# A change to a kernel

A Trainium2 kernel in Tile for eight cores. Each change is traced through the code before it is run; then its result is given, and at the end why.

## The inputs

From the reference program:

~~~python
kernel_name = 'mk_perceiver_d1_seqx_r4_5e67eb'
~~~

The reference program's inputs, by name, type and shape, before any split over the cores:

~~~text
x: bfloat16 [1, 128, 256]
ctx_1024: bfloat16 [1, 12544, 256]
L0_xattn_Wq: bfloat16 [256, 1024]
L0_xattn_Wk: bfloat16 [256, 1024]
L0_xattn_Wv: bfloat16 [256, 1024]
L0_xattn_Wo: bfloat16 [1024, 256]
L0_attn_W_qkv: bfloat16 [768, 256]
L0_attn_proj: bfloat16 [16, 16, 128]
L0_attn_W_out: bfloat16 [256, 256]
L0_attn_b_out: bfloat16 [256]
L0_ffn_gate_w: bfloat16 [16, 256]
L0_ffn_w1: bfloat16 [16, 256, 1024]
L0_ffn_w2: bfloat16 [16, 1024, 256]
~~~

## The kernel

This version passes the check below. Parts that the changes do not touch are left out, as marked.

~~~python
import concourse.bass as bass
from concourse import mybir
BF = mybir.dt.bfloat16
F32 = mybir.dt.float32
ALU = mybir.AluOpType
ACT = mybir.ActivationFunctionType
ENG = mybir.EngineType
MESH = ("core_a", "core_b", "hbm")
GROUPS = [list(range(8))]
NT = 12
E1 = 65
SAFE = (70.0 / 0.125) ** 2
def input_shard_spec():
    return {
        "L0_attn_proj": (MESH, None, None),
        "L0_ffn_w1": (MESH, None, None),
        "L0_ffn_w2": (MESH, None, None),
    }
def kernel(tc, ins, outs):
    nc = tc.nc
    x_d = ins["x"]
    ctx_d = ins["ctx_1024"]
    out_d = outs[0]
    pid = nc.partition_id()
    with tc.sbuf_pool(name="const", bufs=1) as cp, tc.sbuf_pool(name="work", bufs=1) as wp:
        x_sb = cp.tile([128, 256], BF, name="x_sb")
        nc.sync.dma_start(out=x_sb[:], in_=x_d[0])
        nc.scalar.preload_act_table_set("natural_log_exp_and_others")
        ctx_sb = cp.tile([128, NT + 1, 256], BF, name="ctx_sb")
        wq_sb = cp.tile([128, 4, 64], BF, name="wq_sb")
        wko = cp.tile([128, 4, 64], BF, name="wko")
        wk_sb = cp.tile([128, 2, 1024], BF, name="wk_sb")
        wv_sb = cp.tile([128, 2, 1024], BF, name="wv_sb")
        wk_src = ins["L0_xattn_Wk"].rearrange("(c p) n -> p c n", p=128)
        wv_src = ins["L0_xattn_Wv"].rearrange("(c p) n -> p c n", p=128)
        def load_ctx(eng, t, n, row):
            eng.dma_start(out=ctx_sb[:, t:t + n, :],
                          in_=ctx_d[0, bass.ds(row, 128 * n), :].rearrange("(t p) d -> p t d", p=128))
# ... lines 39 to 47 left out
        eps = cp.tile([128, 1], F32, name="eps")
        nc.vector.memset(eps[:], 1e-5)
        lneps = cp.tile([128, 1], F32, name="lneps")
        nc.vector.memset(lneps[:], -18.420680743952367)
        warm = cp.tile([128, 512], BF, name="warm")
        nc.vector.memset(warm[:], 0.0)
        ones = cp.tile([128, 128], BF, name="ones")
        nc.vector.memset(ones[:], 1.0)
        n2 = cp.tile([128, NT + 1], F32, name="n2")
        sc = cp.tile([128, NT + 1], F32, name="sc")
        qn_all = cp.tile([128, 8, 1], F32, name="qn_all")
        fl_all = cp.tile([128, 8, 1], F32, name="fl_all")
        flag = cp.tile([1, 1], mybir.dt.int32, name="flag")
        ident = cp.tile([128, 128], BF, name="ident")
# ... lines 62 to 64 left out
        v_sb = cp.tile([128, NT, 2, 8, E1], BF, name="v_sb")
        nc.vector.memset(v_sb[:, :, :, :, 64:65], 1.0)
        kT = cp.tile([128, 2, 4, NT * 128], BF, name="kT")
        q_x = cp.tile([128, 2, 256], BF, name="q_x")
        wkx = cp.tile([128, 2, 2, 128], BF, name="wkx")
        wvx = cp.tile([128, 2, 2, 128], BF, name="wvx")
        vx_sb = cp.tile([128, 4, E1], BF, name="vx_sb")
        nc.vector.memset(vx_sb[:, :, 64:65], 1.0)
        xfull = cp.tile([128, 2, 8, E1], BF, name="xfull")
        wqk16 = cp.tile([16, 4, 256], BF, name="wqk16")
        wvg = cp.tile([48, 256], BF, name="wvg")
        proj_sb = cp.tile([16, 2, 128], BF, name="proj_sb")
        wout_sb = cp.tile([128, 2, 256], BF, name="wout_sb")
        bout_sb = cp.tile([1, 256], BF, name="bout_sb")
        boutT = cp.tile([128, 2, 1], BF, name="boutT")
        wo_sb = cp.tile([128, 8, 256], BF, name="wo_sb")
        w1_sb = cp.tile([128, 2, 2, 1024], BF, name="w1_sb")
        w2_sb = cp.tile([128, 2, 8, 256], BF, name="w2_sb")
        tri = cp.tile([128, 128], BF, name="tri")
        iota_e = cp.tile([128, 16], mybir.dt.uint32, name="iota_e")
        eoff = cp.tile([1, 16], BF, name="eoff")
        ones_row = cp.tile([1, 128], BF, name="ones_row")
        slot = cp.tile([128, 16, 32], F32, name="slot")
        slotT = cp.tile([64, 8], F32, name="slotT")
        slot_own = cp.tile([128, 2, 10], F32, name="slot_own")
        v1 = cp.tile([128, 2, 17], BF, name="v1")
        eo = cp.tile([64, 256], BF, name="eo")
        eo_all = cp.tile([64, 8, 256], BF, name="eo_all")
        def own_cols(w, i, n):
            return w[:].rearrange("p c (h f) -> p c h f", h=2)[:, :, :, bass.ds(i * n, n)]
        def late_loads(after):
            for w in (wqk16, wk_sb, wv_sb):
# ... lines 97 to 122 left out
        def late_constants():
# ... lines 124 to 126 left out
            nc.gpsimd.iota(iota_e[:], pattern=[[1, 16]], base=0, channel_multiplier=0)
            nc.gpsimd.iota(eoff[:], pattern=[[128, 16]], base=0, channel_multiplier=0, allow_small_or_imprecise_dtypes=True)
            nc.gpsimd.memset(ones_row[:], 1.0)
            nc.gpsimd.memset(slot[:], -1.0)
            nc.gpsimd.iota(slot[:, :, 0:10], pattern=[[128, 16], [1, 10]], base=1, channel_multiplier=0,
                           allow_small_or_imprecise_dtypes=True)
            nc.gpsimd.tensor_copy(out=slot_own[:], in_=slot[:, bass.ds(pid * 2, 2), 0:10])
            nc.gpsimd.memset(eo_all[:], 0.0)
            nc.gpsimd.memset(slotT[:], -1.0)
            for e in range(2):
                nc.gpsimd.iota(slotT[32 * e:32 * e + 10, :], pattern=[[256, 8]], base=128 * e + 1, channel_multiplier=1,
                               allow_small_or_imprecise_dtypes=True)
        def rstd_of(src, name, st=None):
            if st is None:
                st = wp.tile([128, 6], F32, name=name + "_st", tag=name + "_st")
                nc.vector.bn_stats(out=st[:], in_=src)
            mv = wp.tile([128, 2], F32, name=name + "_mv", tag=name + "_mv")
            nc.vector.bn_aggr(out=mv[:], in_=st[:])
            lnv = wp.tile([128, 1], F32, name=name + "_ln", tag=name + "_ln")
            nc.scalar.activation(out=lnv[:], in_=mv[:, 1:2], func=ACT.Ln, bias=eps[:])
            rstd = wp.tile([128, 1], F32, name=name + "_rs", tag=name + "_rs")
            nc.scalar.activation(out=rstd[:], in_=lnv[:], func=ACT.Exp, scale=-0.5)
            return mv, rstd, lnv
        ctxT = cp.tile([128, 2, (NT + 1) * 128], BF, name="ctxT")
        q_all = [cp.tile([128, 8, 128], BF, name=f"q_all{h}") for h in range(2)]
        wall = cp.tile([128, 2, 544], BF, name="wall")
        gateT = cp.tile([128, 2, 16], BF, name="gateT")
        woutT = cp.tile([128, 2, 256], BF, name="woutT")
        wgT = cp.tile([128, 2, 16], BF, name="wgT")
        bg = cp.tile([1, 16], BF, name="bg")
        recv = [wp.tile([128, 8, E1], BF, name=f"recv{h}") for h in range(2)]
        part = [wp.tile([128, 8, E1], BF, name=f"part{h}") for h in range(2)]
        o_sb = wp.tile([128, 2, 64], BF, name="o_sb")
        oT = wp.tile([128, 128], BF, name="oT")
        oT_all = wp.tile([128, 8, 128], BF, name="oT_all")
        def exchange(dst, src, **kw):
            with tc.collective(replica_groups=GROUPS, shared_outs=[dst], sems=1) as cc:
                inc = cc.remote_dma_broadcast_einops(dst, src, remote_sem=cc.sems[0], **kw)
                cc.wait_inc(cc.sems[0], inc, acquire=[dst])
        with tc.psum_pool(name="pa", bufs=1) as pa, tc.manual_schedule(engines={ENG.PE, ENG.DVE, ENG.Activation, ENG.Pool, ENG.SP}):
            with tc.psum_pool(name="ps", bufs=1) as ps:
                def dummy(n):
                    wps = pa.tile([128, 512], F32, name="wps", tag="u", bufs=2)
                    for _ in range(n):
                        nc.tensor.matmul(wps[:], lhsT=warm[:, 0:128], rhs=warm[:], start=True, stop=True)
                def ctx_transpose(t0, n, act=False, tag="u"):
                    ct_ps = pa.tile([128, 2, 512], BF, name="ct_ps", tag=tag, bufs=2 if tag == "u" else 1)
                    for j in range(n):
                        for c in range(2):
                            nc.tensor.transpose(ct_ps[:, c, 128 * j:128 * j + 128], ctx_sb[:, t0 + j, 128 * c:128 * c + 128], ident[:])
                    if act:
                        nc.scalar.copy(out=ctxT[:, :, 128 * t0:128 * (t0 + n)], in_=ct_ps[:, :, 0:128 * n])
                    else:
                        nc.vector.tensor_copy(out=ctxT[:, :, 128 * t0:128 * (t0 + n)], in_=ct_ps[:, :, 0:128 * n])
                def evacuate(dst, src, act):
                    if act:
                        nc.scalar.copy(out=dst, in_=src)
                    else:
                        nc.vector.tensor_copy(out=dst, in_=src)
                def k_cols(i, h):
                    return lambda c: wk_sb[:, c, 512 * h + 128 * i:512 * h + 128 * i + 128]
                def k_pair(i, h, g):
                    k_ps = ps.tile([128, 2, 512], F32, name="kk_ps", tag="S", bufs=2)
                    for j in range(2):
                        for c in range(2):
                            nc.tensor.matmul(k_ps[:, j, :], lhsT=k_cols(i + j, h)(c), rhs=ctxT[:, c, 512 * g:512 * g + 512],
                                             start=c == 0, stop=c == 1)
                    for j in range(2):
                        evacuate(kT[:, h, i + j, 512 * g:512 * g + 512], k_ps[:, j, :], j == 0)
                def k_unit(i, h, g, act):
                    k_ps = pa.tile([128, 512], F32, name="k_ps", tag="u", bufs=2)
                    for c in range(2):
                        nc.tensor.matmul(k_ps[:], lhsT=k_cols(i, h)(c), rhs=ctxT[:, c, 512 * g:512 * g + 512], start=c == 0, stop=c == 1)
                    evacuate(kT[:, h, i, 512 * g:512 * g + 512], k_ps[:], act)
                def v_unit(t, h, act):
                    v_ps = pa.tile([128, 512], F32, name="v_ps", tag="u", bufs=2)
                    for c in range(2):
                        nc.tensor.matmul(v_ps[:], lhsT=ctxT[:, c, 128 * t:128 * t + 128], rhs=wv_sb[:, c, 512 * h:512 * h + 512],
                                         start=c == 0, stop=c == 1)
                    evacuate(v_sb[:, t, h, :, 0:64], v_ps[:].rearrange("p (r d) -> p r d", r=8), act)
                k_units = [(i, h, g) for h in range(2) for g in range(NT // 4) for i in range(4)][4:]
                v_units = [(t, h) for h in range(2) for t in range(NT)]
                def next_k(act=False):
                    if k_units:
                        k_unit(*k_units.pop(0), act)
                def next_v(act=False):
                    if v_units:
                        v_unit(*v_units.pop(0), act)
                def norms(t0, t1):
                    for t in range(t0, t1):
                        nsq = wp.tile([128, 256], BF, name="nsq", tag="nsq", bufs=2)
                        nc.scalar.activation(out=nsq[:], in_=ctx_sb[:, t, :], func=ACT.Square, accum_out=n2[:, t:t + 1])
                ok = wp.tile([128, NT + 1], F32, name="ok")
                qm2 = wp.tile([128, 1], F32, name="qm2")
                def scales(t0, t1):
                    nc.vector.tensor_scalar(out=ok[:, t0:t1], in0=n2[:, t0:t1], scalar1=qm2[:], scalar2=SAFE, op0=ALU.mult, op1=ALU.is_lt)
                    nc.vector.tensor_scalar(out=sc[:, t0:t1], in0=ok[:, t0:t1], scalar1=0.125, scalar2=None, op0=ALU.mult)
                mv, rstd, _ = rstd_of(x_sb[:], "ln1")
                xn = wp.tile([128, 256], BF, name="xn")
                nc.vector.tensor_scalar(out=xn[:], in0=x_sb[:], scalar1=mv[:, 0:1], scalar2=rstd[:], op0=ALU.subtract, op1=ALU.mult)
                dummy(7)
                tp = pa.tile([128, 2, 128], BF, name="tp", tag="acc0")
                for c in range(2):
                    nc.tensor.transpose(tp[:, c, :], xn[:].rearrange("p (k c) -> p c k", c=2)[:, c, :], ident[:])
                xnT = wp.tile([128, 2, 128], BF, name="xnT")
                nc.vector.tensor_copy(out=xnT[:], in_=tp[:])
                dummy(2)
                q_ps = pa.tile([128, 2, 128], F32, name="q_ps", tag="acc0")
# ... lines 235 to 239 left out
                q_own = wp.tile([128, 2, 128], BF, name="q_own")
                nc.vector.tensor_copy(out=q_own[:], in_=q_ps[:])
                norms(0, 2)
                ctx_transpose(0, 2, True)
                wkt_ps = pa.tile([128, 2, 128], BF, name="wkt_ps", tag="acc1")
                for c in range(2):
                    nc.tensor.transpose(wkt_ps[:, c, :], wko[:, 2 * c:2 * c + 2, :].rearrange("p h d -> p (h d)"), ident[:])
                wkT = wp.tile([128, 2, 128], BF, name="wkT")
                nc.vector.tensor_copy(out=wkT[:], in_=wkt_ps[:])
                ctx_transpose(2, 2)
                qt_own = wp.tile([128, 2, 2, 128], BF, name="qt_own")
                sq = wp.tile([128, 2, 2, 128], BF, name="sq")
                qt_ps = [pa.tile([128, 2, 128], F32, name="qt_ps", tag=f"acc{h}") for h in range(2)]
                for h in range(2):
                    for c in range(2):
                        nc.tensor.matmul(qt_ps[h][:, c, :], lhsT=wkT[64 * h:64 * h + 64, c, :],
                                         rhs=q_own[64 * h:64 * h + 64, h, :], start=True, stop=True)
                    nc.scalar.activation(out=sq[:, h], in_=qt_ps[h][:], func=ACT.Square)
                k_pair(0, 0, 0)
                qn_ps = pa.tile([128, 2, 128], F32, name="qn_ps", tag="u", bufs=2)
                for c in range(2):
                    nc.tensor.matmul(qn_ps[:], lhsT=ones[:], rhs=sq[:, :, c, :], start=c == 0, stop=c == 1)
                qn = wp.tile([128, 1], F32, name="qn")
                nc.vector.tensor_reduce(out=qn[:], in_=qn_ps[:].rearrange("p h l -> p (h l)"), axis=mybir.AxisListType.X, op=ALU.max)
                norms(2, 4)
                k_pair(2, 0, 0)
                with tc.collective(replica_groups=GROUPS, shared_outs=[q_all[0][:], q_all[1][:], qn_all[:]], sems=3) as cc:
                    incs = [cc.remote_dma_broadcast_einops(q_all[h][:], q_own[:, h, :], remote_sem=cc.sems[h], repeat="R p f -> S p R f")
                            for h in range(2)]
                    incs.append(cc.remote_dma_broadcast_einops(qn_all[:], qn[:], remote_sem=cc.sems[2], repeat="R p f -> S p R f"))
                    for i, t in enumerate((q_all[0], q_all[1], qn_all)):
                        cc.wait_inc(cc.sems[i], incs[i], acquire=[t[:]])
                late_loads(q_all[1][0:1, 0, 0:1])
                late_constants()
                next_v()
                nc.vector.tensor_reduce(out=qm2[:], in_=qn_all[:].rearrange("p r f -> p (r f)"), axis=mybir.AxisListType.X, op=ALU.max)
                scales(0, 4)
                for h in range(2):
                    nc.vector.tensor_copy(out=qt_own[:, h], in_=qt_ps[h][:])
                wqc = wp.tile([16, 4, 256], BF, name="wqc")
                wvc = wp.tile([48, 256], BF, name="wvc")
                sm = wp.tile([48, 6], F32, name="sm")
                wc = wp.tile([48, 6], F32, name="wc")
                def prep0():
                    nc.vector.tensor_reduce(out=sm[:, 4:5], in_=wvg[:], axis=mybir.AxisListType.X, op=ALU.add)
                    for i in range(4):
                        nc.vector.tensor_reduce(out=sm[0:16, i:i + 1], in_=wqk16[:, i, :], axis=mybir.AxisListType.X, op=ALU.add)
                    nc.vector.tensor_scalar(out=wc[0:16, 0:4], in0=sm[0:16, 0:4], scalar1=1.0 / 256, scalar2=None, op0=ALU.mult)
                    nc.vector.tensor_scalar(out=wc[:, 4:5], in0=sm[:, 4:5], scalar1=1.0 / 256, scalar2=None, op0=ALU.mult)
                    for i in range(4):
                        nc.gpsimd.tensor_scalar(out=wqc[:, i, :], in0=wqk16[:, i, :], scalar1=wc[0:16, i:i + 1], scalar2=None, op0=ALU.subtract)
                    nc.gpsimd.tensor_scalar(out=wvc[:], in0=wvg[:], scalar1=wc[:, 4:5], scalar2=None, op0=ALU.subtract)
                def av(acc, t, h, p_sb):
                    for r in range(8):
                        o = 512 * (r % 2) + 128 * (r // 2)
                        nc.tensor.matmul(acc[r // 4][:, (r % 4) * E1:(r % 4 + 1) * E1], lhsT=p_sb[:, o:o + 128],
                                         rhs=v_sb[:, t, h, r, :], start=(t == 0 and r % 4 == 0), stop=(t == NT - 1),
                                         skip_group_check=True)
                def score(t, h, split=False):
                    p_sb = wp.tile([128, 1024], BF, name="p_sb", tag="p_sb", bufs=5)
                    s_ps = ps.tile([128, 2, 512], F32, name="s_ps", tag="S", bufs=2)
                    banks = [s_ps[:, g, :] for g in range(2)]
                    for r in range(8):
                        i, g = divmod(r, 2)
                        nc.tensor.matmul(banks[g][:, 128 * i:128 * i + 128], lhsT=kT[64 * g:64 * g + 64, h, i, 128 * t:128 * t + 128],
                                         rhs=q_all[h][64 * g:64 * g + 64, r, :], start=True, stop=True, skip_group_check=True)
                    if split:
                        for g in range(2):
                            nc.scalar.activation(out=p_sb[:, 512 * g:512 * g + 512], in_=banks[g], func=ACT.Exp, scale=sc[:, t:t + 1])
                    else:
                        nc.scalar.activation(out=p_sb[:], in_=s_ps[:].rearrange("p a b -> p (a b)"), func=ACT.Exp, scale=sc[:, t:t + 1])
                    return p_sb
                def extra_kv():
                    vx_ps = pa.tile([128, 256], F32, name="vx_ps", tag="u", bufs=2)
                    for c in range(2):
                        nc.tensor.matmul(vx_ps[:], lhsT=ctxT[:, c, 128 * NT:128 * NT + 128], rhs=wvx[:, c].rearrange("p h f -> p (h f)"),
                                         start=c == 0, stop=c == 1)
                    nc.vector.tensor_copy(out=vx_sb[:, :, 0:64], in_=vx_ps[:].rearrange("p (h d) -> p h d", h=4))
                    kx_ps = pa.tile([128, 2, 128], F32, name="kx_ps", tag="u", bufs=2)
                    for h in range(2):
                        for c in range(2):
                            nc.tensor.matmul(kx_ps[:, h, :], lhsT=wkx[:, c, h, :], rhs=ctxT[:, c, 128 * NT:128 * NT + 128], start=c == 0, stop=c == 1)
                    kx = wp.tile([128, 2, 128], BF, name="kx")
                    nc.vector.tensor_copy(out=kx[:], in_=kx_ps[:])
                    return kx
                def extra_scores(kx):
                    sx_ps = pa.tile([128, 2, 2, 128], F32, name="sx_ps", tag="u", bufs=2)
                    for h in range(2):
                        nc.tensor.matmul(sx_ps[:, h], lhsT=kx[:, h, :], rhs=q_x[:, h, :], start=True, stop=True)
                    px = wp.tile([128, 2, 2, 128], BF, name="px")
                    nc.scalar.activation(out=px[:].rearrange("p h r l -> p (h r l)"), in_=sx_ps[:].rearrange("p h r l -> p (h r l)"), func=ACT.Exp,
                                         scale=sc[:, NT:NT + 1])
                    return px
                def extra_av(px):
                    ax_ps = pa.tile([128, 2, 2, E1], F32, name="ax_ps", tag="u", bufs=2)
                    for h in range(2):
                        for r in range(2):
                            nc.tensor.matmul(ax_ps[:, h, r, :], lhsT=px[:, h, r, :], rhs=vx_sb[:, 2 * h + r, :], start=True, stop=True)
                    nc.vector.tensor_copy(out=xfull[:, :, bass.ds(quad * 2, 2), :], in_=ax_ps[:])
                def normalise(h, o):
                    rden = wp.tile([128, 1], F32, name="rden", tag="rden", bufs=2)
                    nc.vector.reciprocal(out=rden[:], in_=o[:, 64:65])
                    nc.vector.tensor_scalar(out=o_sb[:, h, :], in0=o[:, 0:64], scalar1=rden[:], scalar2=None, op0=ALU.mult)
                def merge(h):
                    o_ps = pa.tile([128, E1], F32, name="o_ps", tag="u", bufs=2)
                    for r in range(8):
                        nc.tensor.matmul(o_ps[:], lhsT=ident[:], rhs=recv[h][:, r, :], start=r == 0, stop=r == 7)
                    normalise(h, o_ps[:])
                def safety_flag():
                    okr = wp.tile([128, 1], BF, name="okr")
                    nc.vector.tensor_reduce(out=okr[:], in_=fl_all[:].rearrange("p r f -> p (r f)"), axis=mybir.AxisListType.X, op=ALU.min)
                    fl_ps = pa.tile([1, 1], F32, name="fl_ps", tag="u", bufs=2)
                    nc.tensor.matmul(fl_ps[:], lhsT=okr[:], rhs=ones[:, 0:1], start=True, stop=True)
                    nc.vector.tensor_scalar(out=flag[:], in0=fl_ps[:], scalar1=127.5, scalar2=None, op0=ALU.is_lt)
                def head_out(h):
                    w = slice(64 * h, 64 * h + 64)
                    ot_ps = pa.tile([128, 128], BF, name="ot_ps", tag="u", bufs=2)
                    if h == 0:
                        nc.tensor.transpose(ot_ps[0:64, :], o_sb[:, 0, :], ident[:])
                    else:
                        nc.tensor.transpose(ot_ps[:], o_sb[:].rearrange("p h d -> p (h d)"), ident[:])
                    nc.vector.tensor_copy(out=oT[w, :], in_=ot_ps[w, :])
                    exchange(oT_all[w], oT[w, :], repeat="R p f -> S p R f")
                def flush(h, acc):
                    for b in range(2):
                        dst = part[h][:, 4 * b:4 * b + 4, :]
                        src = acc[b][:].rearrange("p (r e) -> p r e", r=4)
                        if h == 0:
                            nc.vector.tensor_tensor(out=dst, in0=src, in1=xfull[:, 0, 4 * b:4 * b + 4, :], op=ALU.add)
                        elif b == 0:
                            nc.vector.tensor_copy(out=dst, in_=src)
                        else:
                            nc.scalar.copy(out=dst, in_=src)
                    exchange(recv[h][:], part[h][:], rearrange="R p S f -> S p R f")
                accs = [[pa.tile([128, 4 * E1], F32, name=f"acc{b}", tag=f"acc{b}") for b in range(2)], None]
                pend = []
                for i in range(NT):
                    h, t = divmod(2 * i, NT)
                    p_sb = [score(t, h), score(t + 1, h, i == NT - 1)]
                    if i == NT // 2 + 1:
                        accs[1] = [pa.tile([128, 4 * E1], F32, name=f"accb{b}", tag="acc%d" % b) for b in range(2)]
                    if i == NT - 1:
                        for b in range(2):
                            nc.tensor.matmul(accs[1][b][:], lhsT=ident[:], rhs=xfull[:, 1, 4 * b:4 * b + 4, :].rearrange("p r e -> p (r e)"),
                                             start=False, stop=False, skip_group_check=True)
                    if i == 0:
                        ctx_transpose(4, 4, tag="acc0")
                        ctx_transpose(8, 4, tag="acc0")
                        ctx_transpose(12, 1, tag="acc1")
                    units = "k" * (2 if i < 10 else 0) + "v" * (1 if i == NT - 1 else 2)
                    units = {"kkvv": "vkvk"}.get(units, units)
                    n = 0
                    for u in units[:2]:
                        next_k() if u == "k" else next_v()
                        n += 1
                    for a in pend:
                        av(accs[a[1]], *a)
                    if i == NT // 2:
                        flush(0, accs[0])
                    pend = [(t, h, p_sb[0]), (t + 1, h, p_sb[1])]
                    for u in units[2:]:
                        next_k() if u == "k" else next_v()
                    for t0, t1 in {1: [(4, 6)], 2: [(6, 8), (12, 13)], 3: [(8, 10)], 4: [(10, 12)]}.get(i + 1, []):
                        norms(t0, t1)
                    if i == 3:
                        kx = extra_kv()
                    if i == 4:
                        px = extra_scores(kx)
                    if i == 5:
                        extra_av(px)
                    for t0, t1 in {0: [(4, 6)], 1: [(6, 8), (12, 13)], 2: [(8, 10)], 3: [(10, 12)]}.get(i, []):
                        scales(t0, t1)
                    if i == 3:
                        okm = wp.tile([128, 1], F32, name="okm")
                        nc.vector.tensor_reduce(out=okm[:], in_=ok[:], axis=mybir.AxisListType.X, op=ALU.min)
                        exchange(fl_all[:], okm[:], repeat="R p f -> S p R f")
                    if i == 7:
                        prep0()
                    if i == 8:
                        merge(0)
                    if i == 9:
                        head_out(0)
                    if i == 10:
                        safety_flag()
                assert not v_units and not k_units, (v_units, k_units)
                for a in pend:
                    av(accs[1], *a)
                flush(1, accs[1])
            with tc.psum_pool(name="pt", bufs=1) as pt:
                d_ps = pt.tile([128, 512], F32, name="d_ps")
                warming = [True]
                def dummy(n, w=512):
                    for _ in range(n if warming[0] else 0):
                        nc.tensor.matmul(d_ps[:, 0:w], lhsT=warm[:, 0:128], rhs=warm[:, 0:w], start=True, stop=True)
                def project():
                    for r in range(8):
                        y_mm(oT_all[:, r, :], wo_sb[:, r, :], stop=r == 7)
                y_ps = pa.tile([128, 256], F32, name="y_ps", tag="acc1")
                def y_mm(lhsT, rhs, start=False, stop=False):
                    nc.tensor.matmul(y_ps[:], lhsT=lhsT, rhs=rhs, start=start, stop=stop, skip_group_check=True)
                def prep1(s):
                    wf_ps = pt.tile([128, 2, 2, 128], F32, name="wf_ps", tag="kq"[s])
                    for c in range(2):
                        for h in range(2):
                            nc.tensor.matmul(wf_ps[:, c, h, :], lhsT=wqc[:, 2 * s + h, 128 * c:128 * c + 128],
                                             rhs=proj_sb[:, h, :], start=True, stop=True)
                    o = 288 if s == 0 else 0
                    nc.scalar.copy(out=wall[:, :, o:o + 256], in_=wf_ps[:].rearrange("p c h f -> p c (h f)"))
                def prep2():
                    wt_ps = pt.tile([128, 2, 512], BF, name="wt_ps", tag="lg")
                    for c in range(2):
                        nc.tensor.transpose(wt_ps[:, c, 0:48], wvc[:, 128 * c:128 * c + 128], ident[0:48, 0:48])
                        for k in range(2):
                            nc.tensor.transpose(wt_ps[:, c, 128 + 128 * k:256 + 128 * k], wout_sb[:, k, 128 * c:128 * c + 128], ident[:])
                    nc.scalar.copy(out=wall[:, :, 256:288], in_=wt_ps[:, :, 0:32])
                    nc.scalar.copy(out=gateT[:], in_=wt_ps[:, :, 32:48])
                    nc.scalar.copy(out=woutT[:], in_=wt_ps[:, :, 128:384])
                def prep3():
                    wg_ps = pt.tile([128, 3, 16], F32, name="wg_ps", tag="k")
                    for ci in range(2):
                        for co in range(2):
                            nc.tensor.matmul(wg_ps[:, ci, :], lhsT=wout_sb[:, co, 128 * ci:128 * ci + 128], rhs=gateT[:, co, :],
                                             start=co == 0, stop=co == 1)
                    for co in range(2):
                        nc.tensor.matmul(wg_ps[0:1, 2, :], lhsT=boutT[:, co, :], rhs=gateT[:, co, :], start=co == 0, stop=co == 1)
                    nc.scalar.copy(out=wgT[:], in_=wg_ps[:, 0:2, :])
                    nc.scalar.copy(out=bg[:], in_=wg_ps[0:1, 2, :])
                def finish_layers():
                    xb = wp.tile([128, 256], BF, name="xb", tag="xb")
                    nc.vector.tensor_copy(out=xb[:], in_=y_ps[:])
                    t1_ps = pa.tile([128, 2, 128], BF, name="t1_ps", tag="acc0")
# ... lines 471 to 474 left out
                    ez = wp.tile([128, 1], F32, name="ez", tag="ez")
                    nc.scalar.activation(out=ez[:], in_=lnv1[:], func=ACT.Exp, scale=0.5, bias=lneps[:])
                    xbT = wp.tile([128, 2, 128], BF, name="xbT", tag="xbT")
                    nc.vector.tensor_copy(out=xbT[:], in_=t1_ps[:])
                    hb = wp.tile([128, 1], F32, name="hb", tag="hb")
                    nc.vector.tensor_scalar(out=hb[:], in0=lnv1[:], scalar1=0.5, scalar2=None, op0=ALU.mult)
                    q_ps = pt.tile([128, 256], F32, name="q_ps", tag="q")
                    for c in range(2):
                        nc.tensor.matmul(q_ps[:], lhsT=xbT[:, c, :], rhs=wall[:, c, 288:544], start=c == 0, stop=c == 1)
                    k_ps = pt.tile([128, 288], F32, name="k_ps", tag="k")
                    for c in range(2):
                        nc.tensor.matmul(k_ps[:], lhsT=xbT[:, c, :], rhs=wall[:, c, 0:288], start=c == 0, stop=c == 1)
                    lg_ps = pt.tile([128, 16], F32, name="lg_ps", tag="lg")
                    for c in range(2):
                        nc.tensor.matmul(lg_ps[:], lhsT=xbT[:, c, :], rhs=gateT[:, c, :], start=c == 0, stop=False, skip_group_check=True)
                    nc.tensor.matmul(lg_ps[:], lhsT=ones_row[:], rhs=bg[:], start=False, stop=False, skip_group_check=True)
                    y_mm(ones_row[:], bout_sb[:])
                    dummy(8, 256)
                    km = wp.tile([128, 256], F32, name="km", tag="km")
                    qm = wp.tile([128, 256], F32, name="qm", tag="qm")
                    ke = wp.tile([128, 256], F32, name="ke", tag="ke")
                    qe = wp.tile([128, 256], F32, name="qe", tag="qe")
                    kp = wp.tile([128, 256], BF, name="kp", tag="kp")
                    qp = wp.tile([128, 256], BF, name="qp", tag="qp")
                    nc.vector.tensor_scalar(out=qm[:], in0=q_ps[:], scalar1=0.0, scalar2=None, op0=ALU.min)
                    nc.vector.tensor_scalar(out=km[:], in0=k_ps[:, 0:256], scalar1=0.0, scalar2=None, op0=ALU.min)
                    nc.scalar.activation(out=qe[:], in_=qm[:], func=ACT.Exp, scale=rs1[:], bias=hb[:])
                    nc.scalar.activation(out=ke[:], in_=km[:], func=ACT.Exp, scale=rs1[:], bias=hb[:])
                    nc.vector.tensor_scalar(out=v1[:, :, 0:16], in0=k_ps[:, 256:288].rearrange("p (h d) -> p h d", h=2), scalar1=rs1[:],
                                            scalar2=rs1[:], op0=ALU.mult, op1=ALU.mult)
                    nc.vector.scalar_tensor_tensor(out=qp[:], in0=q_ps[:], scalar=0.0, in1=qe[:], op0=ALU.max, op1=ALU.add)
                    nc.vector.scalar_tensor_tensor(out=kp[:], in0=k_ps[:, 0:256], scalar=0.0, in1=ke[:], op0=ALU.max, op1=ALU.add)
                    nc.gpsimd.tensor_copy(out=v1[:, :, 16:17], in_=rs1[:].unsqueeze(1).to_broadcast([128, 2, 1]))
                    qpt_ps = pa.tile([128, 2, 128], BF, name="qpt_ps", tag="u", bufs=2)
                    for h in range(2):
                        nc.tensor.transpose(qpt_ps[:, h, :], qp[:, 128 * h:128 * h + 128], ident[:])
                    kv_ps = pa.tile([128, 2, 17], F32, name="kv_ps", tag="acc0")
                    for h in range(2):
                        nc.tensor.matmul(kv_ps[:, h, :], lhsT=kp[:, 128 * h:128 * h + 128], rhs=v1[:, h, :], start=True, stop=True)
                    dummy(1, 256)
                    qpT = wp.tile([128, 2, 128], BF, name="qpT", tag="qpT")
                    nc.vector.tensor_copy(out=qpT[:], in_=qpt_ps[:])
                    kv = wp.tile([128, 2, 17], BF, name="kv", tag="kv")
                    nc.scalar.copy(out=kv[:], in_=kv_ps[:])
                    a_ps = pa.tile([128, 2, 17], F32, name="a_ps", tag="u", bufs=2)
                    for h in range(2):
                        nc.tensor.matmul(a_ps[:, h, :], lhsT=qpT[:, h, :], rhs=kv[:, h, :], start=True, stop=True)
                    dummy(12, 256)
                    z = wp.tile([128, 2], F32, name="z", tag="z")
                    nc.vector.tensor_scalar(out=z[:], in0=a_ps[:, :, 16], scalar1=ez[:], scalar2=None, op0=ALU.add)
                    rz = wp.tile([128, 2], F32, name="rz", tag="rz")
                    nc.vector.reciprocal(out=rz[:], in_=z[:])
                    a_sb = wp.tile([128, 2, 16], BF, name="a_sb", tag="a_sb")
                    nc.vector.tensor_tensor(out=a_sb[:], in0=a_ps[:, :, 0:16], in1=rz[:].unsqueeze(2).to_broadcast([128, 2, 16]), op=ALU.mult)
                    a_all = wp.tile([128, 8, 32], BF, name="a_all", tag="a_all")
                    exchange(a_all[:], a_sb[:].rearrange("p h d -> p (h d)"), repeat="R p f -> S p R f")
                    at_ps = pa.tile([128, 2, 128], BF, name="at_ps", tag="acc0")
# ... lines 532 to 534 left out
                    aT = wp.tile([128, 2, 128], BF, name="aT", tag="aT")
                    nc.vector.tensor_copy(out=aT[:], in_=at_ps[:])
                    for c in range(2):
                        nc.tensor.matmul(lg_ps[:], lhsT=aT[:, c, :], rhs=wgT[:, c, :], start=False, stop=c == 1, skip_group_check=True)
                    for c in range(2):
                        y_mm(aT[:, c, :], woutT[:, c, :], stop=c == 1)
                    mx8 = wp.tile([128, 8], F32, name="mx8", tag="mx8")
                    ix8 = wp.tile([128, 8], mybir.dt.uint32, name="ix8", tag="ix8")
                    nc.vector.max(out=mx8[:], in_=lg_ps[:])
                    nc.vector.max_index(out=ix8[:], in_max=mx8[:], in_values=lg_ps[:])
                    lg = wp.tile([128, 16], F32, name="lg", tag="lg")
                    nc.scalar.copy(out=lg[:], in_=lg_ps[:])
                    st3 = wp.tile([128, 6], F32, name="st3", tag="st3")
                    nc.vector.bn_stats(out=st3[:], in_=y_ps[:])
                    mask = wp.tile([128, 16], BF, name="mask", tag="mask")
                    nc.vector.tensor_tensor(out=mask[:], in0=iota_e[:], in1=ix8[:, 0:1].to_broadcast([128, 16]), op=ALU.is_equal)
                    mv3, rs3, _ = rstd_of(None, "ln3", st3)
                    rk_ps = pa.tile([128, 16], F32, name="rk_ps", tag="u", bufs=2)
                    nc.tensor.matmul(rk_ps[:], lhsT=ones_row[:], rhs=eoff[:], start=True, stop=False)
                    dummy(1, 256)
                    nc.tensor.matmul(rk_ps[:], lhsT=tri[:], rhs=mask[:], start=False, stop=True)
                    dummy(8, 256)
                    x2c = wp.tile([128, 256], BF, name="x2c", tag="x2c")
                    nc.vector.tensor_scalar(out=x2c[:], in0=y_ps[:], scalar1=mv3[:, 0:1], scalar2=None, op0=ALU.subtract)
                    pos = wp.tile([128, 1], F32, name="pos", tag="pos")
                    scr = wp.tile([128, 16], F32, name="scr", tag="scr")
                    nc.vector.scalar_tensor_tensor(out=scr[:], in0=rk_ps[:], scalar=1.0, in1=mask[:], op0=ALU.mult, op1=ALU.mult, accum_out=pos[:])
                    d_own = wp.tile([128, 20], BF, name="d_own", tag="d_own")
                    nc.vector.tensor_scalar(out=d_own[:], in0=slot_own[:].rearrange("p e c -> p (e c)"), scalar1=pos[:], scalar2=rs3[:],
                                            op0=ALU.is_equal, op1=ALU.mult)
                    dp_ps = pa.tile([128, 2, 20], F32, name="dp_ps", tag="acc0")
                    for c in range(2):
                        nc.tensor.matmul(dp_ps[:, c, :], lhsT=x2c[:, 128 * c:128 * c + 128], rhs=d_own[:], start=True, stop=True)
                    dummy(2, 256)
                    dp = wp.tile([128, 2, 20], BF, name="dp", tag="dp")
                    nc.vector.tensor_copy(out=dp[:], in_=dp_ps[:])
                    hT = wp.tile([128, 2, 8, 10], BF, name="hT", tag="hT")
                    for e in range(2):
                        h_ps = pt.tile([128, 8, 10], F32, name="h_ps", tag="kq"[e])
                        for f in range(8):
                            for c in range(2):
                                nc.tensor.matmul(h_ps[:, f, :], lhsT=w1_sb[:, e, c, 128 * f:128 * f + 128],
                                                 rhs=dp[:, c, 10 * e:10 * e + 10], start=c == 0, stop=c == 1)
                        nc.scalar.activation(out=hT[:, e], in_=h_ps[:], func=ACT.Gelu_apprx_tanh)
                    pe128 = wp.tile([128, 1], F32, name="pe128", tag="pe128")
                    nc.vector.tensor_scalar(out=pe128[:], in0=ix8[:, 0:1], scalar1=128.0, scalar2=None, op0=ALU.mult)
                    prk = wp.tile([128, 1], F32, name="prk", tag="prk")
                    nc.vector.tensor_tensor(out=prk[:], in0=pos[:], in1=pe128[:], op=ALU.subtract)
                    pdiag = wp.tile([128, 2, 128], BF, name="pdiag", tag="pdiag")
                    nc.vector.tensor_scalar(out=pdiag[:, 0, :], in0=ident[:], scalar1=pe128[:], scalar2=None, op0=ALU.mult)
                    nc.vector.tensor_scalar(out=pdiag[:, 1, :], in0=ident[:], scalar1=prk[:], scalar2=None, op0=ALU.mult)
                    pt_ps = pt.tile([64, 128], F32, name="pt_ps", tag="lg")
                    for i in range(2):
                        nc.tensor.matmul(pt_ps[:], lhsT=ones[:, 0:64], rhs=pdiag[:, i, :], start=i == 0, stop=i == 1)
                    eo_ps = [pa.tile([128, 256], F32, name="eo_ps", tag="u", bufs=2) for e in range(2)]
# ... lines 590 to 593 left out
                    nmx = wp.tile([128, 1], F32, name="nmx", tag="nmx")
                    nc.vector.tensor_scalar(out=nmx[:], in0=mx8[:, 0:1], scalar1=rs3[:], scalar2=-1.0, op0=ALU.mult, op1=ALU.mult)
                    le = wp.tile([128, 16], F32, name="le", tag="le")
                    lsum = wp.tile([128, 1], F32, name="lsum", tag="lsum")
                    x2 = wp.tile([128, 256], F32, name="x2", tag="x2")
                    nc.vector.tensor_copy(out=x2[:], in_=y_ps[:])
                    dT = wp.tile([64, 8, 128], BF, name="dT", tag="dT")
# ... lines 601 to 603 left out
                    nc.scalar.copy(out=eo[32:42, :], in_=eo_ps[1][32:42, :])
                    nc.scalar.activation(out=le[:], in_=lg[:], func=ACT.Exp, bias=nmx[:], scale=rs3[:], accum_out=lsum[:])
                    wgt = wp.tile([128, 1], F32, name="wgt", tag="wgt")
                    nc.vector.reciprocal(out=wgt[:], in_=lsum[:])
# ... lines 608 to 613 left out
                    f_ps = pt.tile([128, 256], F32, name="f_ps", tag="k")
                    for r in range(8):
                        nc.tensor.matmul(f_ps[:], lhsT=dT[:, r, :], rhs=eo_all[:, r, :], start=r == 0, stop=r == 7)
                    o_fin = wp.tile([128, 256], BF, name="o_fin", tag="o_fin")
                    nc.vector.scalar_tensor_tensor(out=o_fin[:], in0=f_ps[:], scalar=wgt[:], in1=x2[:], op0=ALU.mult, op1=ALU.add)
                    nc.sync.dma_start(out=out_d[0], in_=o_fin[:])
                dummy(11, 256)
                merge(1)
                y_mm(ident[:], x_sb[:], start=True)
                prep2()
                head_out(1)
                prep1(0)
                prep1(1)
# ... lines 627 to 629 left out
                project()
                dummy(5, 256)
                finish_layers()
                unsafe = nc.values_load(flag[:], min_val=0, max_val=1)
                with tc.If(unsafe > 0):
                    warming[0] = False
                    wvo = wp.tile([128, 2, 128], BF, name="wvo")
                    nc.gpsimd.tensor_copy(out=wvo[:].rearrange("p c (h d) -> p c h d", h=2), in_=own_cols(wv_sb, pid, 64))
                    rmax = wp.tile([128, 2], F32, name="rmax")
                    nc.vector.memset(rmax[:], -1e30)
                    oacc = wp.tile([128, 2, E1], F32, name="oacc")
                    nc.vector.memset(oacc[:], 0.0)
                    with tc.For_i(0, 98, 1) as it:
                        cx = wp.tile([128, 256], BF, name="cx")
                        nc.sync.dma_start(out=cx[:], in_=ctx_d[0, bass.ds(it * 128, 128), :])
                        cxt_ps = pa.tile([128, 2, 2, 128], BF, name="cxt_ps", tag="acc0")
                        for c in range(2):
                            nc.tensor.transpose(cxt_ps[:, 0, c, :], cx[:, 128 * c:128 * c + 128], ident[:])
                            nc.tensor.transpose(cxt_ps[:, 1, c, :], cx[:].rearrange("p (k c) -> p c k", c=2)[:, c, :], ident[:])
                        cxT = wp.tile([128, 2, 2, 128], BF, name="cxT")
                        nc.vector.tensor_copy(out=cxT[:], in_=cxt_ps[:])
                        ve_ps = pt.tile([128, 128], F32, name="ve_ps", tag="k")
                        for c in range(2):
                            nc.tensor.matmul(ve_ps[:], lhsT=cxT[:, 0, c, :], rhs=wvo[:, c, :], start=c == 0, stop=c == 1)
                        ve = wp.tile([128, 2, E1], BF, name="ve")
                        nc.vector.memset(ve[:, :, 64:65], 1.0)
                        nc.vector.tensor_copy(out=ve[:, :, 0:64], in_=ve_ps[:].rearrange("p (h d) -> p h d", h=2))
                        for h in range(2):
                            se_ps = pt.tile([128, 128], F32, name="se_ps", tag="q")
                            for c in range(2):
                                nc.tensor.matmul(se_ps[:], lhsT=qt_own[:, h, c, :], rhs=cxT[:, 1, c, :], start=c == 0, stop=c == 1)
                            tm = wp.tile([128, 1], F32, name="tm", tag="tm")
                            nc.vector.tensor_reduce(out=tm[:], in_=se_ps[:], axis=mybir.AxisListType.X, op=ALU.max)
                            nm = wp.tile([128, 1], F32, name="nm", tag="nm")
                            nc.vector.tensor_scalar(out=nm[:], in0=tm[:], scalar1=0.125, scalar2=rmax[:, h:h + 1], op0=ALU.mult, op1=ALU.max)
                            nc.vector.tensor_scalar(out=nm[:], in0=nm[:], scalar1=-1.0, scalar2=None, op0=ALU.mult)
                            fix = wp.tile([128, 1], F32, name="fix", tag="fix")
                            nc.scalar.activation(out=fix[:], in_=rmax[:, h:h + 1], func=ACT.Exp, bias=nm[:])
                            nc.vector.tensor_scalar(out=rmax[:, h:h + 1], in0=nm[:], scalar1=-1.0, scalar2=None, op0=ALU.mult)
                            pe = wp.tile([128, 128], BF, name="pe", tag="pe")
                            nc.scalar.activation(out=pe[:], in_=se_ps[:], func=ACT.Exp, scale=0.125, bias=nm[:])
                            pet_ps = pa.tile([128, 128], BF, name="pet_ps", tag="u", bufs=2)
                            nc.tensor.transpose(pet_ps[:], pe[:], ident[:])
                            peT = wp.tile([128, 128], BF, name="peT", tag="peT")
                            nc.vector.tensor_copy(out=peT[:], in_=pet_ps[:])
                            oe_ps = pa.tile([128, E1], F32, name="oe_ps", tag="u", bufs=2)
                            nc.tensor.matmul(oe_ps[:], lhsT=peT[:], rhs=ve[:, h, :], start=True, stop=True)
                            nc.vector.scalar_tensor_tensor(out=oacc[:, h, :], in0=oacc[:, h, :], scalar=fix[:], in1=oe_ps[:], op0=ALU.mult, op1=ALU.add)
                    for h in range(2):
                        normalise(h, oacc[:, h, :])
                        head_out(h)
                    y_mm(ident[:], x_sb[:], start=True)
                    project()
                    finish_layers()
~~~

## The check

Each version is built for the chip and then run in the instruction-level simulator with its race detector on. The run must end, and the outputs must be finite and agree with the reference within bounds. A version can fail by a data race, a semaphore race, a deadlock, NaN or inf, wrong values, a read of memory that it has not written, or a refusal by the build. The simulator fills memory that was never written with NaN and refuses most reads of bytes that still belong to an earlier tile. Tile gives a tile its slot at its first write; tiles of one tag take their slots in the order in which the code first writes them, while other ready work may be reordered; a deadlock over slots is found when the kernel is built.

## Change 1, to the kernel above

~~~diff
--- before.py
+++ after.py
@@ -185,16 +185,8 @@
                         nc.vector.tensor_copy(out=dst, in_=src)
                 def k_cols(i, h):
                     return lambda c: wk_sb[:, c, 512 * h + 128 * i:512 * h + 128 * i + 128]
-                def k_pair(i, h, g):
-                    k_ps = ps.tile([128, 2, 512], F32, name="kk_ps", tag="S", bufs=2)
-                    for j in range(2):
-                        for c in range(2):
-                            nc.tensor.matmul(k_ps[:, j, :], lhsT=k_cols(i + j, h)(c), rhs=ctxT[:, c, 512 * g:512 * g + 512],
-                                             start=c == 0, stop=c == 1)
-                    for j in range(2):
-                        evacuate(kT[:, h, i + j, 512 * g:512 * g + 512], k_ps[:, j, :], j == 0)
-                def k_unit(i, h, g, act):
-                    k_ps = pa.tile([128, 512], F32, name="k_ps", tag="u", bufs=2)
+                def k_unit(i, h, g, act, pool=pa, tag="u"):
+                    k_ps = pool.tile([128, 512], F32, name="k_ps", tag=tag, bufs=2)
                     for c in range(2):
                         nc.tensor.matmul(k_ps[:], lhsT=k_cols(i, h)(c), rhs=ctxT[:, c, 512 * g:512 * g + 512], start=c == 0, stop=c == 1)
                     evacuate(kT[:, h, i, 512 * g:512 * g + 512], k_ps[:], act)
@@ -247,22 +239,26 @@
                 wkT = wp.tile([128, 2, 128], BF, name="wkT")
                 nc.vector.tensor_copy(out=wkT[:], in_=wkt_ps[:])
                 ctx_transpose(2, 2)
-                qt_own = wp.tile([128, 2, 2, 128], BF, name="qt_own")
+                def folded_query(h):
+                    qt_ps = pa.tile([128, 2, 128], F32, name="qt_ps", tag=f"acc{h}")
+                    for c in range(2):
+                        nc.tensor.matmul(qt_ps[:, c, :], lhsT=wkT[64 * h:64 * h + 64, c, :],
+                                         rhs=q_own[64 * h:64 * h + 64, h, :], start=True, stop=True)
+                    return qt_ps
                 sq = wp.tile([128, 2, 2, 128], BF, name="sq")
-                qt_ps = [pa.tile([128, 2, 128], F32, name="qt_ps", tag=f"acc{h}") for h in range(2)]
                 for h in range(2):
-                    for c in range(2):
-                        nc.tensor.matmul(qt_ps[h][:, c, :], lhsT=wkT[64 * h:64 * h + 64, c, :],
-                                         rhs=q_own[64 * h:64 * h + 64, h, :], start=True, stop=True)
-                    nc.scalar.activation(out=sq[:, h], in_=qt_ps[h][:], func=ACT.Square)
-                k_pair(0, 0, 0)
-                qn_ps = pa.tile([128, 2, 128], F32, name="qn_ps", tag="u", bufs=2)
+                    qt_ps = folded_query(h)
+                    nc.scalar.activation(out=sq[:, h], in_=qt_ps[:], func=ACT.Square)
+                k_unit(0, 0, 0, True)
+                k_unit(1, 0, 0, False)
+                qn_ps = pa.tile([128, 2, 128], F32, name="qn_ps", tag="acc0")
                 for c in range(2):
                     nc.tensor.matmul(qn_ps[:], lhsT=ones[:], rhs=sq[:, :, c, :], start=c == 0, stop=c == 1)
                 qn = wp.tile([128, 1], F32, name="qn")
                 nc.vector.tensor_reduce(out=qn[:], in_=qn_ps[:].rearrange("p h l -> p (h l)"), axis=mybir.AxisListType.X, op=ALU.max)
+                k_unit(2, 0, 0, True, ps, "S")
+                k_unit(3, 0, 0, False, ps, "S")
                 norms(2, 4)
-                k_pair(2, 0, 0)
                 with tc.collective(replica_groups=GROUPS, shared_outs=[q_all[0][:], q_all[1][:], qn_all[:]], sems=3) as cc:
                     incs = [cc.remote_dma_broadcast_einops(q_all[h][:], q_own[:, h, :], remote_sem=cc.sems[h], repeat="R p f -> S p R f")
                             for h in range(2)]
@@ -274,8 +270,6 @@
                 next_v()
                 nc.vector.tensor_reduce(out=qm2[:], in_=qn_all[:].rearrange("p r f -> p (r f)"), axis=mybir.AxisListType.X, op=ALU.max)
                 scales(0, 4)
-                for h in range(2):
-                    nc.vector.tensor_copy(out=qt_own[:, h], in_=qt_ps[h][:])
                 wqc = wp.tile([16, 4, 256], BF, name="wqc")
                 wvc = wp.tile([48, 256], BF, name="wvc")
                 sm = wp.tile([48, 6], F32, name="sm")
@@ -384,9 +378,22 @@
                                              start=False, stop=False, skip_group_check=True)
                     if i == 0:
                         ctx_transpose(4, 4, tag="acc0")
-                        ctx_transpose(8, 4, tag="acc0")
-                        ctx_transpose(12, 1, tag="acc1")
+                        ctx_transpose(8, 4, tag="acc1")
+                    if i == 1:
+                        ctx_transpose(12, 1)
                     units = "k" * (2 if i < 10 else 0) + "v" * (1 if i == NT - 1 else 2)
+                    if i == 9:
+                        merge(0)
+                    if i == 10:
+                        head_out(0)
+                    if i == 11:
+                        safety_flag()
+                    if i == 3:
+                        kx = extra_kv()
+                    if i == 4:
+                        px = extra_scores(kx)
+                    if i == 5:
+                        extra_av(px)
                     units = {"kkvv": "vkvk"}.get(units, units)
                     n = 0
                     for u in units[:2]:
@@ -401,12 +408,6 @@
                         next_k() if u == "k" else next_v()
                     for t0, t1 in {1: [(4, 6)], 2: [(6, 8), (12, 13)], 3: [(8, 10)], 4: [(10, 12)]}.get(i + 1, []):
                         norms(t0, t1)
-                    if i == 3:
-                        kx = extra_kv()
-                    if i == 4:
-                        px = extra_scores(kx)
-                    if i == 5:
-                        extra_av(px)
                     for t0, t1 in {0: [(4, 6)], 1: [(6, 8), (12, 13)], 2: [(8, 10)], 3: [(10, 12)]}.get(i, []):
                         scales(t0, t1)
                     if i == 3:
@@ -415,12 +416,6 @@
                         exchange(fl_all[:], okm[:], repeat="R p f -> S p R f")
                     if i == 7:
                         prep0()
-                    if i == 8:
-                        merge(0)
-                    if i == 9:
-                        head_out(0)
-                    if i == 10:
-                        safety_flag()
                 assert not v_units and not k_units, (v_units, k_units)
                 for a in pend:
                     av(accs[1], *a)
@@ -635,6 +630,9 @@
                     warming[0] = False
                     wvo = wp.tile([128, 2, 128], BF, name="wvo")
                     nc.gpsimd.tensor_copy(out=wvo[:].rearrange("p c (h d) -> p c h d", h=2), in_=own_cols(wv_sb, pid, 64))
+                    qt_own = wp.tile([128, 2, 2, 128], BF, name="qt_own")
+                    for h in range(2):
+                        nc.vector.tensor_copy(out=qt_own[:, h], in_=folded_query(h)[:])
                     rmax = wp.tile([128, 2], F32, name="rmax")
                     nc.vector.memset(rmax[:], -1e30)
                     oacc = wp.tile([128, 2, E1], F32, name="oacc")
~~~

### Trace

1. The diff, hunk by hunk.
 - Hunk 1: `k_pair` goes; `k_unit` gains `pool=pa, tag="u"`. Touches tags "u" (two slots) and "S" (two slots).
 - Hunk 2: `qt_ps` now comes from `folded_query(h)`, tag `acc{h}` in `pa`. The first K group becomes four `k_unit` calls, `qn_ps` moves from "u" to "acc0", and `norms(2, 4)` moves after the K units.
 - Hunk 3: the early copy of `qt_ps` into `qt_own` goes.
 - Hunk 4: `ctx_transpose(8, 4)` moves to "acc1", and `ctx_transpose(12, 1)` moves to `i == 1` on "u". `merge(0)`, `head_out(0)` and `safety_flag()` move to the front of trips 9, 10 and 11. The extra K/V steps move to the front of trips 3, 4 and 5.
 - Hunks 5 and 6: the old places of those calls go.
 - Hunk 7: inside `tc.If(unsafe > 0)`, `qt_own` is filled by `folded_query(h)`, so "acc0" and "acc1" get new tiles there.

2. Hunk 1: do the banks fit? `pa` holds "u" at 2 banks, "acc0" at 1 and "acc1" at 1, so 4. `ps` holds "S", whose largest tile, `s_ps` [128,2,512] F32, is 2 banks, times 2 slots gives 4. The total is 8 of 8, and the one-bank `k_ps` on "S" does not enlarge it. Each group writes 512 F32, one bank, with `start=c == 0, stop=c == 1`. Fits.

3. Does every `kT` column of group 0 still get written? The units are (0,0,0), (1,0,0), (2,0,0), (3,0,0), going to `kT[:, 0, i, 0:512]` for i = 0..3. `k_units` is still cut by `[4:]`, which removes exactly these four. Their `ctxT` columns 0 to 511 come from `ctx_transpose(0, 2, True)` and `ctx_transpose(2, 2)`, both earlier. Covered.

4. Early slots. On "acc0" the order is tp, q_ps, qt_ps(0), qn_ps. `qt_ps(0)` is last read by the Square into `sq[:, 0]`, and `qn_ps` reads `sq`, so its matmul follows that read anyway. On "acc1" the order is wkt_ps, qt_ps(1). With the late copy gone, both `qt_ps` tiles end at their Square. On "u" the transposes, then k(0) and k(1), each have their evacuation written before a third tile needs the slot. No cycle here.

5. Trip i = 0. The scores use t = 0 and 1, whose K group is 0. Then `ctx_transpose(4, 4, tag="acc0")` follows `qn_ps`, which ended at the `qn` reduce, and `ctx_transpose(8, 4, tag="acc1")` follows `qt_ps(1)`. `pend` is empty, so `accs[0]` is first written at i = 1, after both transposes have been copied to `ctxT` by DVE. Those DVE copies precede in DVE order anything that depends on `accs[0]`. The two K units of trip 0 read group 1, columns 512 to 1023, written by the first of those transposes. Sound.

6. Trip i = 1 and the extra block. `ctx_transpose(12, 1)` writes `ctxT` columns 1536 to 1663 through "u". Their reader is `extra_kv` at i = 3, using `128 * NT:128 * NT + 128`, the same range, two trips later. At i = 2 the scores use t = 4, 5, group 1: trips 0 and 1 ran two K units each ("vkvk"), which completes group 1. `extra_scores` at i = 4 uses `sc[:, 12:13]`, written by `scales(12, 13)` at i = 1. `extra_av` at i = 5 fills `xfull` before `flush(0, accs[0])` at i = 6. The loads of `wkx`, `wvx` and `q_x` lie in lines left out and are not altered. Order holds.

7. Trips 9 to 11. `recv[0]` arrives through the exchange in `flush` at i = 6, and `merge(0)` at i = 9 reads it after `acquire`. `head_out(0)` at i = 10 reads `o_sb[:, 0, :]` written by `normalise` one trip earlier. `safety_flag()` at i = 11 reads `fl_all`, exchanged at i = 3. `flag` is written before `nc.values_load(flag[:]...)`. Each uses a short "u" tile with its reader next. Closes.

8. Hunk 7, operands. `wkT` and `q_own` are `wp` tiles with names used once, so they still hold their bytes in the branch. In `folded_query` both operands start at partition `64 * h` and the output is 128 F32 columns per c. `qt_own` is written before the loop's `lhsT=qt_own[:, h, c, :]`. Legal as instructions.

9. Hunk 7, the slots: who holds "acc0" and "acc1" there? For h = 0, the earlier "acc0" tile is `dp_ps` of the first `finish_layers()`, last read by the copy to `dp`. The slot is free, and the DVE copy of `qt_ps` frees it again before `cxt_ps` in the loop. For h = 1 the tag is "acc1", which has one slot. The preceding holder is `y_ps = pa.tile([128, 256], F32, name="y_ps", tag="acc1")`, first written by `y_mm(ident[:], x_sb[:], start=True)` after `merge(1)`.

10. When is `y_ps` finished with? It is one tile object, allocated once outside the branch and captured by `y_mm` and `finish_layers`. Its accesses do not end with the first `finish_layers()`. Inside the branch, after the loop, come `y_mm(ident[:], x_sb[:], start=True)`, `project()` and a second `finish_layers()`, which reads it in `xb`, `st3`, `x2c` and `x2`. A tile's release depends on all its accessors, so the slot comes free only after the second `nc.vector.tensor_copy(out=x2[:], in_=y_ps[:])`.

11. Could another slot serve `qt_ps(1)`? `pa` is opened with `bufs=1`, and `folded_query` passes no `bufs`, so "acc1" has exactly one. Could the later accesses to `y_ps` go ahead of `qt_ps(1)`? PE is under `tc.manual_schedule`, so its matmuls stay in written order, with `qt_ps(1)` in front. The data forbids it too: `qt_own[:, 1]` feeds `se_ps`, then `pe`, `oacc`, `normalise(1)`, `head_out(1)`, `oT_all` and `project()`, which writes `y_ps`.

12. That makes a circle: the first matmul of `qt_ps(1)` needs the release of `y_ps`; that release needs the second `project()` and `finish_layers()`; those need `qt_own[:, 1]`, hence `qt_ps(1)`. The version before the change avoided it: its branch put only `cxt_ps` and the `acc0` tiles of `finish_layers` on an acc tag, and the `qt_ps` copies were made before the main loop. Whether `flag` is ever set does not matter, because the branch is scheduled as part of the kernel either way.

13. Weighing. Steps 2 to 8 leave nothing open on printed lines; the reshuffled main loop keeps its producers ahead of its readers. The single fault is in steps 9 to 12: `folded_query(1)` wants the one "acc1" slot while `y_ps` still has uses ahead. It is certain on every schedule and is met when slots are assigned, before any simulation. The forecast is a deadlock over slots found by the build.

Verdict before the run: it deadlocks (chance of passing: 4 in 100).

### Result

The version deadlocked.

~~~text
concourse.bass_interp.DeadlockException: Deadlock detected!
Tile qt_ps_1473 (needed by I-1474, InstMatmult from kernel.py::245) is waiting for a slot of tag 'acc1' of pool 'pa' (bufs=1); all of that tag's slots are held by y_ps_1115.
If the tiles on a line above must be live at the same time, raise bufs= for their tag or give some of them another tag.
Core 0, ins I-1475, InstMatmult from kernel.py::245 deadlocked waiting for instruction I-1474, InstMatmult from kernel.py::245 to start in instruction I-1475
Core 0, ins I-1476, InstTensorCopy from kernel.py::635 deadlocked waiting for instruction I-1474, InstMatmult from kernel.py::245 to complete in instruction I-1476
Core 0, ins I-1476, InstTensorCopy from kernel.py::635 deadlocked waiting for instruction I-1475, InstMatmult from kernel.py::245 to complete in instruction I-1476
Core 0, ins I-1478, InstMemset from kernel.py::637 deadlocked waiting for instruction I-1476, InstTensorCopy from kernel.py::635 to start in instruction I-1478
Core 0, ins I-1480, InstMemset from kernel.py::639 deadlocked waiting for instruction I-1478, InstMemset from kernel.py::637 to start in instruction I-1480
Core 0, ins I-1481, BassTileLoopBlock from kernel.py::640 deadlocked waiting for instruction I-1480, InstMemset from kernel.py::639 to complete in instruction I-1481
Core 0, ins I-1481, BassTileLoopBlock from kernel.py::640 deadlocked waiting for instruction I-1476, InstTensorCopy from kernel.py::635 to complete in instruction I-1481
Core 0, ins I-1481, BassTileLoopBlock from kernel.py::640 deadlocked waiting for instruction I-1478, InstMemset from kernel.py::637 to complete in instruction I-1481
Core 0, ins I-1481, BassTileLoopBlock from kernel.py::640 deadlocked waiting for instruction I-1475, InstMatmult from kernel.py::245 to start in instruction I-1481
Core 0, ins I-1549, InstReciprocal from kernel.py::335 deadlocked waiting for inst
~~~

## Trying a fix

Steps 9 to 12 found this: qt_ps_1473, needed by I-1474 at line 245, waits for the one 'acc1' slot that y_ps_1115 holds. The branch needs another tag; "acc0" is free there, and each tile on it ends at its copy into qt_own.

~~~diff
--- before.py
+++ after.py
@@ -240,6 +240,6 @@
                 nc.vector.tensor_copy(out=wkT[:], in_=wkt_ps[:])
                 ctx_transpose(2, 2)
-                def folded_query(h):
-                    qt_ps = pa.tile([128, 2, 128], F32, name="qt_ps", tag=f"acc{h}")
+                def folded_query(h, tag="acc0"):
+                    qt_ps = pa.tile([128, 2, 128], F32, name="qt_ps", tag=tag)
                     for c in range(2):
                         nc.tensor.matmul(qt_ps[:, c, :], lhsT=wkT[64 * h:64 * h + 64, c, :],
@@ -248,5 +248,5 @@
                 sq = wp.tile([128, 2, 2, 128], BF, name="sq")
                 for h in range(2):
-                    qt_ps = folded_query(h)
+                    qt_ps = folded_query(h, f"acc{h}")
                     nc.scalar.activation(out=sq[:, h], in_=qt_ps[:], func=ACT.Square)
                 k_unit(0, 0, 0, True)
~~~

The early calls keep "acc0" and "acc1". In the branch both tiles take "acc0" in turn: the second waits only for the DVE copy of the first, and `cxt_ps` for the copy of the second. That wait also separates the two row tiles' writes to the bank. No bank is added, since each tile is 1 KiB. What remains is a fault in the reordered main loop that the build stopped short of; steps 2 to 8 hold. Chance of passing: 88 in 100.

The patched version passed the check.

The run confirms that with both branch tiles on "acc0" the build finds slots and the check passes; the patched version was not run on a chip. That "acc0" is free there rests partly on left-out lines of `finish_layers`, and the pass bears it out. The patch cures the fault and keeps the whole change. The second branch tile now waits for the copy of the first. Tag "u", with its two slots, is another candidate.

## Why change 1 failed

The rule that decides is Tile's slot rule: a slot comes free only after every use of its tile, and a use inside the branch counts as well. The message fits it, since it names `y_ps_1115` as the holder of the one "acc1" slot; the uses of `y_ps` still ahead wait for `qt_ps(1)`, both by data and by PE's written order. Before the change these lines were protected because both `qt_ps` tiles were allocated and copied into `qt_own` before the main loop, when `y_ps` had not yet been written, and the branch asked for no new "acc1" tile.

On a chip. The build stops while the instructions are being ordered, so no program exists and nothing reaches a chip.

The trace in hindsight. The forecast was right, and by the real cause. The deciding steps 9 to 12 hold.

Step 9 on "acc0", with `dp_ps` as the last holder, rests partly on left-out lines of `finish_layers`; the patched version puts both branch tiles on that tag and passes. Step 6 leaves the loads of `wkx`, `wvx` and `q_x` unseen.

The patched version passes with the moved main-loop calls unaltered, which settles for the check the doubts of steps 4 to 7. The trace named no second fault, and the run showed none.

To carry over. When a change moves a helper that allocates a tile into a later branch, list which tiles hold that tag's slots there, and whether any of them has a later use that must wait for the moved code, through its data or through an engine's fixed order. If every slot of the tag is held in this way, the build finds a deadlock.
